# A change to a kernel

A Trainium2 kernel in raw Bass. Each change is traced through the code before it is run; then its result is given, and at the end why.

## The inputs

The reference program's inputs, by name, type and shape:

~~~text
x: float32 [8, 64, 256]
ctx_1024: float32 [8, 1601, 256]
L0_xattn_ln_gamma: float32 [256]
L0_xattn_ln_beta: float32 [256]
L0_xattn_w_q: float32 [256, 1024]
L0_xattn_w_kv: float32 [256, 2048]
L0_xattn_w_out: float32 [1024, 256]
L0_xattn_b_out: float32 [256]
L0_xattn_gate: float32 [1]
L0_attn_Wq: float32 [256, 512]
L0_attn_Wk: float32 [256, 512]
L0_attn_Wv: float32 [256, 512]
L0_attn_Wo: float32 [512, 256]
L0_attn_bo: float32 [256]
L0_ffn_W_router: float32 [256, 8]
L0_ffn_b_router: float32 [8]
L0_ffn_W1: float32 [8, 256, 1024]
L0_ffn_b1: float32 [8, 1024]
L0_ffn_W2: float32 [8, 1024, 256]
L0_ffn_b2: float32 [8, 256]
~~~

## The kernel

This version passes the check below. Parts that the changes do not touch are left out, as marked.

~~~python
from contextlib import ExitStack
import concourse.bass as bass
from concourse import mybir
# ... lines 4 to 9 stand in the diff
P = 128
B, Q, D = 8, 64, 256
S = 1601
H, DH = 16, 64
TOK = B * Q
MT = TOK // P
DT = D // P
TPB = H * Q // P
GT = 4
GW = GT * P
NG = B * TPB // GT
GPB = NG // B
SJ = (S + P - 1) // P
SL = S - (SJ - 1) * P
NSLOT = NG * SJ
CNW = 2 * D + 2
# ... lines 26 to 31 left out
PR = 4
LH, LD = 8, 64
HID = LH * LD
HP = HID // P
# ... lines 36 to 41 stand in the diff
SPREAD = CHAIN_AT[2] + CHAIN_LEN
LAST = dict(zip((2, 4, 6, 7, 8, 11, 12, 14), range(SPREAD - DRAIN, CHAIN_LEN - 1)))
W_HI_AT = SPREAD - 5
# ... lines 45 to 67 left out
def build(nc, x, ctx_n, ctx_t, gamma, beta, w_q, w_kt, w_v, w_out, b_out, gate, Wq, Wk, Wv, Wo, bo,
          W_router, b_router, W1, b1, W2, b2, out):
    with ExitStack() as es:
        def sb(name, shape, dt=F32):
            return es.enter_context(nc.sbuf_tensor(name, shape, dt))
# ... lines 73 to 78 stand in the diff
        bo_b = sb("bo_b", [P, D])
        tg = sb("tg", [P, 2])
        zero = sb("zero", [P, 1])
        mhalf = sb("mhalf", [P, 1])
        stats = sb("stats", [P, MT, 6])
        mv = sb("mv", [P, MT, 2])
        sd = sb("sd", [P, MT])
        rstd = sb("rstd", [P, MT])
        with nc.sbuf_tensor("stage_b", [P, 2, B, 2 * P], F32) as stage_b:
            pass
        with nc.sbuf_tensor("wv_sb", [P, DT, H * DH], F32) as wv_sb, \
                nc.sbuf_tensor("wout_sb", [P, TPB, D], F32) as wout_sb:
            pass
        h_hi = sb("h_hi", [P, FT, TOK], F32R)
        with nc.sbuf_tensor("wkt_sb", [P, TPB, D], F32) as wkt_sb:
            pass
        with nc.sbuf_tensor("oT", [P, TPB, TOK], F32) as oT:
            pass
        with nc.sbuf_tensor("stage_a", [P, 2, B, 2 * P], F32) as stage_a:
            pass
        h_lo = sb("h_lo", [P, FT, TOK], F32R)
# ... lines 100 to 103 left out
        b1_sb = sb("b1_sb", [P, NE, FT])
        b2_sb = sb("b2_sb", [NE, D])
        eidx = sb("eidx", [P, NE])
# ... lines 107 to 109 left out
        logit = sb("logit", [P, MT, NE])
        top = sb("top", [P, MT, 8])
        topi = sb("topi", [P, MT, 8], U32)
        topf = sb("topf", [P, MT, 2])
# ... lines 114 to 116 left out
        tw = sb("tw", [P, MT, 2])
        sel = sb("sel", [P, MT, NE])
        gw = sb("gw", [P, MT, NE])
        gwT = sb("gwT", [NE, TOK])
        score_scope = ExitStack()
        def ssb(name, shape):
            return score_scope.enter_context(nc.sbuf_tensor(name, shape, F32R))
# ... lines 124 to 129 left out
        def csb(name, shape):
            return chain_scope.enter_context(nc.sbuf_tensor(name, shape, F32))
        lw_sb = csb("lw_sb", [P, 3, DT, HID])
        ln_out = csb("ln_out", [P, 2, D])
        lnT = csb("lnT", [P, 2, DT, P])
        ke = csb("ke", [P, 2, HP, P])
        qe = csb("qe", [P, 2, HID])
# ... lines 137 to 145 stand in the diff
            pass
        lnT_hi = sb("lnT_hi", [P, DT, TOK], F32R)
        with nc.sbuf_tensor("cmax", [P, 2, GW], F32) as cmax:
            pass
        lnT_lo = sb("lnT_lo", [P, DT, TOK], F32R)
        mcol = sb("mcol", [P, GT])
        rsum = sb("rsum", [P, GT])
        with nc.sbuf_tensor("u_sb", [P, GT, D], F32) as u_sb:
            pass
        h_f = sb("h_f", [P, 2, TOK])
        with nc.sbuf_tensor("xnT", [P, DT, TOK], F32) as xnT:
# ... lines 157 to 159 left out
        def lsb(name, shape, dt=F32):
            return loop_scope.enter_context(nc.sbuf_tensor(name, shape, dt))
        cn = lsb("cn", [P, SJ, CNW], F32R)
        pro_scope = ExitStack()
        def psb(name, shape, dt=F32):
            return pro_scope.enter_context(nc.sbuf_tensor(name, shape, dt))
# ... lines 166 to 182 left out
        def tsb(name, shape, dt=F32):
            return tail.enter_context(nc.sbuf_tensor(name, shape, dt))
        w1_hi = tsb("w1_hi", [P, 2, DT, FF], F32R)
        w1_lo = tsb("w1_lo", [P, 2, DT, FF], F32R)
# ... lines 187 to 192 stand in the diff
        wps = es.enter_context(nc.psum_tensor("wps", [P, 2, 512], F32))
        trp = [sps[:, 0, :], sps[:, 1, :]]
        up, wp = wps[:, 0, :], wps[:, 1, :]
# ... lines 196 to 224 left out
        scores_ok = sem("scores_ok")
# ... lines 226 to 231 left out
        mbc_ok = sem("mbc_ok")
# ... lines 233 to 246 left out
        chain_dve = [sem(f"chain_dve{m}") for m in range(MT)]
# ... lines 248 to 251 left out
        b2_added = sem("b2_added")
        w1_in = [sem(f"w1_in{i}") for i in range(2)]
        w2_in = [sem(f"w2_in{i}") for i in range(2)]
        whi_ok = sem("whi_ok")
        w_ready = sem("w_ready")
        h_ok = sem("h_ok")
        hf_ok = sem("hf_ok")
        hh_ok = sem("hh_ok")
        hl_ok = sem("hl_ok")
        y_ok = sem("y_ok")
# ... lines 262 to 267 stand in the diff
        def fixed(v):
            return isinstance(v, int) and v <= 0
        def wait(eng, s, v):
            if not fixed(v):
                eng.wait_ge(s, v)
# ... lines 273 to 280 left out
        def w_quarter(s, part):
            if part < DT:
# ... lines 283 to 288 stand in the diff
            return (slice(0, (MT - 1) * P), slice((MT - 1) * P, TOK))[p]
        def small_h(f):
            return slice((f % (FT // 2)) * P, (f % (FT // 2) + 1) * P)
# ... lines 292 to 297 left out
        def hbank(f):
            return [trp[0], trp[1], up, wp][f % 4]
# ... lines 300 to 327 left out
        def _(sp):
# ... lines 329 to 367 left out
            def qk_stored():
                for i in range(STAGED):
                    sp.wait_ge(qk_out[i], 16 * (TPB // STAGED))
            def load_weights():
                sp.dma_start(wv_sb[:], w_v.rearrange("(t p) n -> p t n", p=P)).then_inc(tw_in, 16)
                sp.dma_start(wout_sb[:], w_out.rearrange("(t p) n -> p t n", p=P)).then_inc(tw_in, 16)
                sp.dma_start(wo_sb[:], Wo.rearrange("(t p) n -> p t n", p=P)).then_inc(tw_in, 16)
                sp.dma_start(wr_sb[:], W_router.rearrange("(t p) n -> p t n", p=P)).then_inc(tw_in, 16)
                sp.dma_start(br_b[:], b_router.partition_broadcast(P)).then_inc(tw_in, 16)
                sp.dma_start(bout_b[:], b_out.partition_broadcast(P)).then_inc(tw_in, 16)
                sp.dma_start(bo_b[:], bo.partition_broadcast(P)).then_inc(tw_in, 16)
# ... lines 379 to 389 stand in the diff
            for i in range(1, NPASS - 1):
                load_pass(i, 1)
            load_pass(NPASS - 1, NPASS - 1)
            sp.wait_ge(scores_ok, NSLOT)
# ... lines 394 to 410 stand in the diff
        def _(pool):
            steps = [0]
            def link(ins):
                steps[0] += 1
                ins.then_inc(pool_step, 1)
                pool.wait_ge(pool_step, steps[0])
# ... lines 417 to 422 stand in the diff
                last = pool.memset(cn[:, j, D:D + 2].bitcast(F32), 1.0)
            last.then_inc(ones_ok, 1)
            pool.iota(eidx[:], pattern=[[1, NE]], base=0, channel_multiplier=0,
                      allow_small_or_imprecise_dtypes=True).then_inc(eidx_ok, 1)
            def split(src, hi, lo, hi_count, done):
# ... lines 428 to 430 left out
                pool.tensor_tensor(hi, src, z.broadcast_to(tuple(src.shape)), ALU.add).then_inc(split_hi, 1)
                pool.wait_ge(split_hi, hi_count + 1)
                pool.tensor_tensor(lo, src, hi.bitcast(F32), ALU.subtract).then_inc(done, 1)
# ... lines 434 to 445 left out
                split_pass(i, 1)
            split_pass(NPASS - 1, NPASS - 1)
# ... lines 448 to 469 stand in the diff
            act.activation(sd[:], mv[:, :, 1], ACT.Sqrt).then_inc(sd_ok, 1)
            def q_high(t):
                act.wait_ge(pro_q, t + 1)
                act.activation(qT_hi[:, t, :], q_bank(t), ACT.Copy, scale=float(DH) ** -0.5).then_inc(pro_qh, 1)
# ... lines 474 to 538 left out
            def chain(m, o):
                r, bank = m % 2, chain_bank(m)
# ... lines 541 to 559 left out
                elif o == 7:
                    after_pe("QT")
                    act.activation(lqT[:, r, :, :].rearrange("p t q -> p (t q)"), bank,
                                   ACT.Copy).then_inc(chain_act[m], 1)
                elif o == 10:
                    after_pe("OT")
                    act.activation(lo_T[:, r, :, :].rearrange("p t q -> p (t q)"), bank,
                                   ACT.Copy).then_inc(chain_act[m], 1)
                elif o == 13:
# ... lines 569 to 572 left out
                    act.activation(lnT_hi[:, :, m * P:(m + 1) * P], ps, ACT.Copy).then_inc(chain_act[m], 1)
                    act.activation(lnT[:, r, :, :], ps, ACT.Copy).then_inc(chain_act[m], 1)
# ... lines 575 to 584 stand in the diff
                act.wait_ge(h_ok, p * FT + (f + 1))
                wait(act, hl_ok, p * FT + (f - 1))
                act.activation(h_f[:, f % 2, c], hbank(f)[:, c], ACT.Relu, bias=b1_ap(i, s, f)).then_inc(hf_ok, 1)
            act.wait_ge(tw_in, 16 * NTW)
            act.activation(tg[:, 1:2], tg[:, 0:1], ACT.Tanh).then_inc(tanh_ok, 1)
            for k in range(NSLOT, SPREAD):
                for m in chains_in(k, 1):
                    chain(m, k - CHAIN_AT[m])
                if k < DRAIN:
                    slot(0, k, k)
# ... lines 595 to 608 stand in the diff
                if f % (FT // 2) == 0:
                    act.wait_ge(h_ok, FT + (x + 1) * (FT // 2))
# ... lines 611 to 627 stand in the diff
            def step(ins):
                steps[0] += 1
# ... lines 630 to 637 left out
            dve.tensor_scalar(mv[:, :, 1], mv[:, :, 1], 1.0 + EPS, EPS + EPS * EPS, ALU.mult, ALU.add).then_inc(var_ok, 1)
# ... lines 639 to 744 left out
            def chain(m, o):
                r, bank = m % 2, chain_bank(m)
                x_m = x_sb[:, m, :]
# ... lines 748 to 751 left out
                def after(name):
                    dve.wait_ge(chain_dve[m], DVE_NO[name])
                def done(ins):
                    ins.then_inc(chain_dve[m], 1)
                def norm_stats(x_step, a, b):
                    after(x_step)
                    done(dve.bn_stats(stats[:, m, :], x_m))
                    after(a)
                    done(dve.bn_aggr(mv[:, m, :], stats[:, m, :]))
                    after(b)
# ... lines 762 to 769 stand in the diff
                    done(dve.tensor_reduce(lmax[:, m, w, :], heads(bank), AX.X, ALU.max))
                    after(a)
                    done(dve.tensor_tensor(heads(buf), heads(bank),
# ... lines 773 to 813 left out
                elif o == 13:
                    after_act("lnT2")
                    cols = slice(m * P, (m + 1) * P)
                    if m == 0:
                        dve.wait_ge(mbc_ok, NG)
                    done(dve.tensor_tensor(lnT_lo[:, :, cols], bank[:, 0:D].rearrange("p (t q) -> p t q", q=P),
                                           lnT_hi[:, :, cols].bitcast(F32), ALU.subtract))
                elif o == 14:
# ... lines 822 to 824 left out
                    done(dve.max(top[:, m, :], logit[:, m, :]))
                    after("top")
                    done(dve.tensor_tensor(tdiff[:, m:m + 1], top[:, m, 1:2], top[:, m, 0:1], ALU.subtract))
# ... lines 828 to 833 stand in the diff
                    after("1+e")
                    done(dve.reciprocal(tw[:, m, 0:1], tsum[:, m:m + 1]))
                    after("w0")
                    done(dve.tensor_tensor(tw[:, m, 1:2], tw[:, m, 0:1], texp[:, m:m + 1], ALU.mult))
                    after("w1")
                    done(dve.tensor_scalar(gw[:, m, :], eidx[:], topf[:, m, 0:1], tw[:, m, 0:1],
                                           ALU.is_equal, ALU.mult))
                    done(dve.tensor_scalar(sel[:, m, :], eidx[:], topf[:, m, 1:2], tw[:, m, 1:2],
# ... lines 842 to 847 stand in the diff
                if isinstance(i, int):
                    return gw[:, m, i * 2 + s:i * 2 + s + 1]
                return gw[:].rearrange("p m e -> p (m e)")[:, bass.ds(i * 2 + (m * NE + s), 1)]
            def split_h(p, f):
                c = h_cols(p)
                dve.wait_ge(hf_ok, p * FT + (f + 1))
                wait(dve, y_ok, p * FT + (f + 1 - FT))
                dve.tensor_copy(h_hi[:, f, c], h_f[:, f % 2, c]).then_inc(hh_ok, 1)
                dve.wait_ge(hh_ok, p * FT + (f + 1))
                dve.tensor_tensor(h_lo[:, f, c], h_f[:, f % 2, c], h_hi[:, f, c].bitcast(F32),
                                  ALU.subtract).then_inc(hl_ok, 1)
            def add_y(i, s, p, last=False):
                for m in tiles(p):
                    dve.wait_ge(y_ok, p * FT + (m + 1) * FT // MT if last else (p + 1) * FT)
                    dve.scalar_tensor_tensor(out=x_sb[:, m, :], in0=scp[:, m, 0:D], scalar=gate_ap(i, s, m),
                                             in1=x_sb[:, m, :], op0=ALU.mult, op1=ALU.add).then_inc(y_stage, 1)
                    dve.wait_ge(y_stage, tile_no(p, m) + 1)
                    dve.scalar_tensor_tensor(out=x_sb[:, m, :], in0=scp[:, m, D:2 * D], scalar=gate_ap(i, s, m),
                                             in1=x_sb[:, m, :], op0=ALU.mult, op1=ALU.add).then_inc(yc_ok, 1)
            for k in range(NSLOT, SPREAD):
                for m in chains_in(k, 1):
                    chain(m, k - CHAIN_AT[m])
                if k < DRAIN:
# ... lines 871 to 881 stand in the diff
                src = h_f[:, x, :].rearrange("p (f q) -> p f q", q=P)
                dve.tensor_copy(h_hi[:, fs, c], src).then_inc(hh_ok, FT // 2)
                dve.wait_ge(hh_ok, FT + (x + 1) * (FT // 2))
                dve.tensor_tensor(h_lo[:, fs, c], src, h_hi[:, fs, c].bitcast(F32),
                                  ALU.subtract).then_inc(hl_ok, FT // 2)
            chain(MT - 1, 15)
            dve.wait_ge(gates_pe, 1)
            dve.tensor_copy(gwT[:], hbank(3)[0:NE, :]).then_inc(gwT_ok, 1)
            add_y(0, 0, 0)
            dve.wait_ge(gates_pe, 2)
            dve.wait_ge(yc_ok, MT - 1)
            for x in range(2):
                dve.tensor_tensor(x_sb[:, 2 * x:2 * x + 2, :], x_sb[:, 2 * x:2 * x + 2, :],
# ... lines 895 to 910 stand in the diff
            for m in range(MT):
                pe.wait_ge(xn_ok, m + 1)
# ... lines 913 to 967 left out
            def times_context(i, u):
# ... lines 969 to 972 left out
                for t in range(GT):
# ... lines 974 to 979 left out
                    hi, lo = pt_hi[0:rows(j), r, cols], pt_lo[0:rows(j), r, cols]
# ... lines 981 to 1045 left out
            def chain(m, o):
# ... lines 1047 to 1052 left out
                def done(ins):
                    ins.then_inc(chain_pe[m], 1)
# ... lines 1055 to 1097 left out
                elif o in (8, 9):
# ... lines 1099 to 1104 left out
                    for t in range(HP):
                        for hr in head_rows:
                            h = slice(t * P + hr.start, t * P + hr.stop)
                            n0 = (b * HP + t) * LD
# ... lines 1109 to 1119 left out
                elif o == 11:
                    after_act("lo_T")
                    for t in range(HP):
                        ins = pe.matmul(bank[:, 0:D], lo_T[:, r, t, :], wo_sb[:, t, :],
                                        start=t == 0, stop=t == HP - 1)
                    done(ins)
# ... lines 1126 to 1132 stand in the diff
                    after_dve("lnT_lo")
                    for dt in range(DT):
                        ins = pe.matmul(bank[:, 0:NE], lnT[:, r, dt, :], wr_sb[:, dt, :],
                                        start=dt == 0, stop=dt == DT - 1)
                    done(ins)
            def h_tile(s, p, f, e):
                if f == 0:
                    pe.wait_ge(w_ready, e * 4 + DT)
                if isinstance(p, int) and p == 0:
                    if f == 0:
                        for m in tiles(0):
                            pe.wait_ge(chain_dve[m], DVE_NO["logit"])
                wait(pe, hf_ok, p * FT + (f - 3))
                c, n = h_cols(p), 0
                for dt in range(DT):
                    for w, v in ((w1_hi, lnT_hi), (w1_hi, lnT_lo), (w1_lo, lnT_hi)):
                        ins = pe.matmul(hbank(f)[:, c], w[:, s, dt, f * P:(f + 1) * P], v[:, dt, c],
                                        start=n == 0, stop=n == 5)
                        n += 1
                ins.then_inc(h_ok, 1)
            def y_tile(s, p, f, e):
                if f == 0:
                    pe.wait_ge(w_ready, (e + 1) * 4)
                pe.wait_ge(hl_ok, p * FT + (f + 1))
                for m in tiles(p):
                    if f == 0 and not (isinstance(p, int) and p < 2):
                        wait(pe, yc_ok, tile_no(p, m) - (MT - 1))
                    ms = slice(m * P, (m + 1) * P)
                    pe.matmul(scp[:, m, :], h_hi[:, f, ms], w2_sp[:, s, f, :], start=f == 0, stop=False)
# ... lines 1162 to 1172 stand in the diff
                if k < DRAIN:
                    slot(0, k, k)
                for m in chains_in(k, 0):
                    chain(m, k - CHAIN_AT[m])
            for n in range(2 * FT):
# ... lines 1178 to 1186 stand in the diff
                c, n = h_cols(1), 0
                for dt in range(DT):
                    for w, v in ((w1_hi, lnT_hi), (w1_hi, lnT_lo), (w1_lo, lnT_hi)):
                        ins = pe.matmul(hbank(f // (FT // 2))[:, small_h(f)], w[:, 0, dt, f * P:(f + 1) * P],
                                        v[:, dt, c], start=n == 0, stop=n == 5)
# ... lines 1192 to 1197 stand in the diff
            pe.wait_ge(chain_dve[MT - 1], DVE_NO["gw"])
# ... lines 1199 to 1241 stand in the diff
    from concourse.bass_utils import run_bass_kernel_spmd
    a = {k: np.asarray(v) for k, v in inputs.items()}
    inner = H * DH
# ... lines 1245 to 1273 left out
~~~

## The check

Each version is built for the chip and then run in the instruction-level simulator with its race detector on. The run must end, and the outputs must be finite and agree with the reference within bounds. A version can fail by a data race, a semaphore race, a deadlock, NaN or inf, wrong values, a read of memory that it has not written, or a refusal by the build. The simulator fills memory that was never written with NaN and refuses most reads of bytes that still belong to an earlier tile. The race detector takes semaphore waits and drains, with what follows from them, as order. Queue order serves between TensorE's matmuls and transposes, except in the row-tile case below; on another engine it does not order a compute instruction's write after an earlier compute instruction's read, whatever the distance. It also counts as data races, when nothing orders them, two engines on one PSUM bank and 32-partition quadrant, reads included; two matmuls from different row tiles of one tiling mode into one bank and quadrant; and two Pool instructions in which different Q7 cores both read or both write the same 16 partitions, the cores being counted from each operand's start partition. A wait on an engine's compute instruction covers its earlier compute instructions. Most reads of SBUF or PSUM bytes last written under another tensor's name are refused, padding included.

## Change 1, to the kernel above

~~~diff
--- before.py
+++ after.py
@@ -4,6 +4,7 @@
 F32 = mybir.dt.float32
 F32R = mybir.dt.float32r
 U32 = mybir.dt.uint32
+I32 = mybir.dt.int32
 ALU = mybir.AluOpType
 ACT = mybir.ActivationFunctionType
 AX = mybir.AxisListType
@@ -36,6 +37,12 @@
 NE, FF = 8, 1024
 FT = FF // P
 EPS = 1e-5
+TK = 2 * P
+NOV = 3
+NZ = NE - 1 + NOV
+NU = NZ + 1
+ROWS = NE * TOK
+ZERO_AT = 2 * SJ + 3
 DRAIN = (NG + 1) * SJ + V_O + 1
 CHAIN_AT = [NSLOT, NSLOT + 5, NSLOT + 15, DRAIN]
 CHAIN_LEN = 16
@@ -73,6 +80,9 @@
         def sem(name):
             return es.enter_context(nc.semaphore(name))
         qk_dram = nc.dram_tensor("qk_scratch", (B * TPB, P, DT * P), F32, kind="Internal").ap()
+        xg_dram = nc.dram_tensor("xg_scratch", (ROWS, D), F32, kind="Internal").ap()
+        yg_dram = nc.dram_tensor("yg_scratch", (ROWS, D), F32, kind="Internal").ap()
+        zrow = sb("zrow", [P, P])
         x_sb = sb("x_sb", [P, MT, D])
         ident = sb("ident", [P, P])
         bout_b = sb("bout_b", [P, D])
@@ -137,9 +147,19 @@
         kn = csb("kn", [P, 2, HID])
         v_sb = csb("v_sb", [P, 2, HID])
         cbd = csb("cbd", [P, 2, 2, HP, LD])
+        xln = csb("xln", [P, MT, D])
+        before_it = csb("before_it", [P, P])
+        all_ones = csb("all_ones", [P, P])
         lqT = ke
         lo_T = qe[:].rearrange("p r (t q) -> p r t q", q=P)
         chain_scope.close()
+        sparse_scope = ExitStack()
+        def zsb(name, shape, dt=F32):
+            return sparse_scope.enter_context(nc.sbuf_tensor(name, shape, dt))
+        xg_sb = zsb("xg_sb", [P, 2, 2, D])
+        ybuf = zsb("ybuf", [P, 2, 2, D])
+        ytok = zsb("ytok", [P, MT, 2, D])
+        sparse_scope.close()
         for n, size in enumerate((DT * S, DT * S, 2 * DT * GW, 2 * DT * GW)):
             sb(f"score_place{n}", [P, size])
         with nc.sbuf_tensor("raw", [P, RR, DT, P], F32) as raw:
@@ -187,6 +207,23 @@
         w2_sp = tsb("w2_sp", [P, 2, FT, 2 * D], F32R)
         w1_raw = tsb("w1_raw", [P, 2, DT, FF])
         w2_raw = tsb("w2_raw", [P, 2, FT, D])
+        tsb("under_p", [P, (SJ * CNW + 2 * SJ * GW + 2 * GW + 2 * PR * GW) - (6 * DT * FF + 6 * FT * D)])
+        onehot = tsb("onehot", [P, MT, 2, NE])
+        cnt = tsb("cnt", [P, MT, NE])
+        pos = tsb("pos", [P, MT, NE])
+        both = tsb("both", [P, MT, 2, NE])
+        slotf = tsb("slotf", [P, MT, 2])
+        slot_i = tsb("slot_i", [P, MT, 2], I32)
+        tw2 = tsb("tw2", [P, MT, 2])
+        tri = tsb("tri", [P, NE, NE])
+        trio = tsb("trio", [P, NE, NE])
+        counted = tsb("counted", [P, NE, NE])
+        overe = tsb("overe", [P, NE])
+        overi = tsb("overi", [P, NE])
+        pick = tsb("pick", [P, NOV, NE])
+        unit_f = tsb("unit_f", [P, NOV])
+        unit_i = tsb("unit_i", [P, NOV], I32)
+        b1_over = tsb("b1_over", [P, NOV, FT])
         tail.close()
         sps = es.enter_context(nc.psum_tensor("sps", [P, 2, 512], F32))
         scp = es.enter_context(nc.psum_tensor("scp", [P, GT, 512], F32))
@@ -262,6 +299,23 @@
         y_stage = sem("y_stage")
         yc_ok = sem("yc_ok")
         stored = sem("stored")
+        zero_ok = sem("zero_ok")
+        zeroed = sem("zeroed")
+        mats_ok = sem("mats_ok")
+        rank_ok = sem("rank_ok")
+        route = sem("route")
+        scattered = sem("scattered")
+        over_ok = sem("over_ok")
+        b1_in = sem("b1_in")
+        xg_in = [sem(f"xg_in{i}") for i in range(2)]
+        xt_pe = sem("xt_pe")
+        xt_hi_ok = sem("xt_hi_ok")
+        xt_lo_ok = sem("xt_lo_ok")
+        ya_ok = sem("ya_ok")
+        yb_ok = sem("yb_ok")
+        yg_out = [sem(f"yg_out{i}") for i in range(2)]
+        gathered = [sem(f"gathered{m}") for m in range(MT)]
+        add_ok = sem("add_ok")
         head_rows = (slice(0, Q), slice(Q, P))
         def chains_in(k, odd):
             return [m for m in range(odd, MT, 2) if 0 <= k - CHAIN_AT[m] < CHAIN_LEN]
@@ -283,6 +337,14 @@
                 return w1_raw[:, s, part, :], w1_hi[:, s, part, :], w1_lo[:, s, part, :]
             fs = slice((part - DT) * FT // 2, (part - DT + 1) * FT // 2)
             return w2_raw[:, s, fs, :], w2_sp[:, s, fs, 0:D], w2_sp[:, s, fs, D:2 * D]
+        xT_hi = lnT_hi[:].rearrange("p t (r q) -> p r t q", r=2)
+        xT_lo = lnT_lo[:].rearrange("p t (r q) -> p r t q", r=2)
+        def unit_done(w):
+            return 16 if w == 0 else 16 + FT * w
+        def low_count(w):
+            return 4 * (w + 1)
+        def b1_unit(w, f):
+            return b1_sb[:, w, f:f + 1] if w < NE else b1_over[:, w - NE, f:f + 1]
         def h_cols(p):
             if not isinstance(p, int) or p >= 2:
                 return slice(0, TOK)
@@ -379,11 +441,20 @@
                 sp.dma_start(tg[:, 0:1], gate.partition_broadcast(P)).then_inc(tw_in, 16)
                 sp.dma_start(b1_sb[:], b1).then_inc(tw_in, 16)
                 sp.dma_start(b2_sb[:], b2).then_inc(tw_in, 16)
+            def clear_rows():
+                sp.wait_ge(zero_ok, 1)
+                for dst, n in ((xg_dram, ROWS // P), (yg_dram[0:TOK, :], TOK // P)):
+                    v = dst.rearrange("(n p) d -> p n d", p=P)
+                    for h in range(DT):
+                        sp.dma_start(v[:, :, h * P:(h + 1) * P],
+                                     zrow[:].unsqueeze(1).broadcast_to((P, n, P))).then_inc(zeroed, 16)
             def load_pass(i, of):
                 for u in range(PASS):
                     if of == 0 and u == SJ:
                         qk_stored()
                         load_weights()
+                    if of == 0 and u == ZERO_AT:
+                        clear_rows()
                     for job in slot_jobs(of * PASS + u):
                         load_job(shift(job, -of), i)
             load_pass(0, 0)
@@ -394,17 +465,51 @@
             for i, w in ((1, Wk), (0, Wq), (2, Wv)):
                 sp.dma_start(lw_sb[:, i, :, :], w.rearrange("(t p) n -> p t n", p=P)).then_inc(lw_in, 16)
             sp.wait_ge(pv_ok, NSLOT)
-            def load_expert(e, i, s):
-                wait(sp, w_ready, (i * 2 + s - 1) * 4)
-                sp.dma_start(w1_raw[:, s, :, :], W1[e].rearrange("(t p) n -> p t n", p=P)).then_inc(w1_in[s], 16)
-                sp.dma_start(w2_raw[:, s, :, :], W2[e].rearrange("(t p) n -> p t n", p=P)).then_inc(w2_in[s], 16)
-            load_expert(0, 0, 0)
-            load_expert(1, 0, 1)
-            for i in range(1, NE // 2):
-                load_expert(i * 2, i, 0)
-                load_expert(i * 2 + 1, i, 1)
+            over_e = []
+            def rows_of(z):
+                if z < NE - 1:
+                    r0 = (z + 1) * TOK
+                else:
+                    r0 = over_e[z - (NE - 1)] * TOK + TK
+                return bass.ds(r0, TK)
+            def load_unit(w):
+                s = w % 2
+                if w >= 2:
+                    sp.wait_ge(w_ready, low_count(w - 2))
+                if w == NE:
+                    sp.wait_ge(over_ok, OVER_NO["unit"])
+                    for i in range(NOV):
+                        over_e.append(sp.value_load(unit_i[0:1, i:i + 1], min_val=0, max_val=NE - 1))
+                        sp.dma_start(b1_over[:, i, :], b1[:, bass.ds(over_e[i], 1), :]).then_inc(b1_in, 16)
+                e = bass.ds(w if w < NE else over_e[w - NE], 1)
+                sp.dma_start(w1_raw[:, s, :, :],
+                             W1[e, :, :].rearrange("o (t p) n -> p (o t) n", p=P)).then_inc(w1_in[s], 16)
+                sp.dma_start(w2_raw[:, s, :, :],
+                             W2[e, :, :].rearrange("o (t p) n -> p (o t) n", p=P)).then_inc(w2_in[s], 16)
+            def load_x(z):
+                if z == 0:
+                    sp.wait_ge(scattered, 16 * 2 * MT)
+                if z >= 2:
+                    sp.wait_ge(xt_pe, z - 1)
+                sp.dma_start(xg_sb[:, z % 2, :, :],
+                             xg_dram[rows_of(z), :].rearrange("(a p) d -> p a d", p=P)).then_inc(xg_in[z % 2], 16)
+            def store_y(z):
+                sp.wait_ge(yb_ok, z + 1)
+                sp.dma_start(yg_dram[rows_of(z), :].rearrange("(a p) d -> p a d", p=P),
+                             ybuf[:, z % 2, :, :]).then_inc(yg_out[z % 2], 16)
+            load_unit(0)
+            load_unit(1)
+            load_unit(2)
+            load_x(0)
+            load_x(1)
+            for z in range(NZ):
+                if z + 3 < NU:
+                    load_unit(z + 3)
+                if z + 2 < NZ:
+                    load_x(z + 2)
+                store_y(z)
             for m in range(MT):
-                sp.wait_ge(yc_ok, (NE - 1) * MT + m + 1)
+                sp.wait_ge(add_ok, 2 * (m + 1))
                 sp.dma_start(out[P * m:P * (m + 1), :], x_sb[:, m, :]).then_inc(stored, 16)
             sp.wait_ge(stored, 16 * MT)
         @block.gpsimd
@@ -417,6 +522,7 @@
             link(pool.memset(ident[:], 0.0))
             link(pool.memset(zero[:], 0.0))
             link(pool.memset(mhalf[:], -0.5))
+            pool.memset(zrow[:], 0.0).then_inc(zero_ok, 1)
             pool.affine_select(out=ident[:], in_=ident[:], compare_op=ALU.not_equal, fill=1.0, base=0,
                                pattern=[[-1, P]], channel_multiplier=1).then_inc(ident_ok, 1)
             for j in range(SJ):
@@ -448,22 +554,50 @@
             def chain_rstd(m, which):
                 pool.wait_ge(chain_dve[m], DVE_NO[("eps1", "eps2")[which - 1]])
                 pool.tensor_tensor(rstd[:, m:m + 1], mv[:, m, 1:2], mhalf[:], ALU.pow).then_inc(chain_pool[m], 1)
-            def low_weights(i, s, part):
-                raw_w, hi, lo = w_quarter(s, part)
-                pool.wait_ge(whi_ok, (i * 2 + s) * 4 + part + 1)
+            def low_weights(w, part):
+                raw_w, hi, lo = w_quarter(w % 2, part)
+                pool.wait_ge(whi_ok, w * 4 + part + 1)
                 pool.tensor_tensor(lo, raw_w, hi.bitcast(F32), ALU.subtract).then_inc(w_ready, 1)
+            def scatter(m):
+                if m == 0:
+                    pool.wait_ge(zeroed, 16 * 2 * DT)
+                pool.wait_ge(route, ROUTE_NO["slot_b" if m == MT - 1 else "slot_a"])
+                pool.wait_ge(chain_dve[m], DVE_NO["ln2"])
+                for j in range(2):
+                    pool.indirect_dma_start(
+                        xg_dram, bass.IndirectOffsetOnAxis(slot_i[:, m, j:j + 1], 0),
+                        xln[:, m, :], None).then_inc(scattered, 16)
+            def gather(m):
+                for j in range(2):
+                    pool.indirect_dma_start(
+                        ytok[:, m, j, :], None, yg_dram,
+                        bass.IndirectOffsetOnAxis(slot_i[:, m, j:j + 1], 0)).then_inc(gathered[m], 16)
+            pool.wait_ge(scores_ok, NSLOT)
+            link(pool.memset(all_ones[:], 1.0))
+            pool.affine_select(out=before_it[:], in_=all_ones[:], compare_op=ALU.is_gt, fill=0.0, base=0,
+                               pattern=[[1, P]], channel_multiplier=-1).then_inc(mats_ok, 1)
             for m, which in ((0, 1), (1, 1), (0, 2), (2, 1), (1, 2), (3, 1), (2, 2)):
                 chain_rstd(m, which)
+            pool.wait_ge(mbc_ok, NG)
+            pool.iota(trio[:], pattern=[[1, NE], [-1, NE]], base=1, channel_multiplier=0,
+                      allow_small_or_imprecise_dtypes=True).then_inc(mats_ok, 1)
             for part in range(4):
-                low_weights(0, 0, part)
-            low_weights(0, 1, 0)
+                low_weights(0, part)
+            low_weights(1, 0)
             chain_rstd(3, 2)
-            for part in range(1, 4):
-                low_weights(0, 1, part)
-            for i in range(1, NE // 2):
-                for s in range(2):
-                    for part in range(4):
-                        low_weights(i, s, part)
+            for m in range(MT - 1):
+                scatter(m)
+            low_weights(1, 1)
+            scatter(MT - 1)
+            for part in range(2, 4):
+                low_weights(1, part)
+            for w in range(2, NU):
+                for part in range(4):
+                    low_weights(w, part)
+            for i in range(2):
+                pool.wait_ge(yg_out[i], 16 * (NZ // 2))
+            for m in range(MT):
+                gather(m)
         @block.scalar
         def _(act):
             act.wait_ge(var_ok, 1)
@@ -575,10 +709,12 @@
                 elif o == 15:
                     after_dve("diff")
                     act.activation(texp[:, m:m + 1], tdiff[:, m:m + 1], ACT.Exp).then_inc(chain_act[m], 1)
-            def high_weights(i, s, part):
+            def high_weights(w, part):
+                s = w % 2
                 raw_w, hi, _ = w_quarter(s, part)
-                act.wait_ge(w1_in[s] if part < DT else w2_in[s], 16 * (i + 1))
-                wait(act, y_ok, (i * 2 + s) * FT if not (isinstance(i, int) and i == 0) else 0)
+                act.wait_ge(w1_in[s] if part < DT else w2_in[s], 16 * (w // 2 + 1))
+                if w >= 2:
+                    act.wait_ge(y_ok, unit_done(w - 2))
                 act.activation(hi, raw_w, ACT.Copy).then_inc(whi_ok, 1)
             def relu(i, s, p, f):
                 c = h_cols(p)
@@ -595,14 +731,14 @@
                 for m in chains_in(k, 0):
                     chain(m, k - CHAIN_AT[m])
                 if k - W_HI_AT in range(4):
-                    high_weights(0, 0, k - W_HI_AT)
+                    high_weights(0, k - W_HI_AT)
             for n in range(2 * FT):
                 if n < FT:
                     relu(0, 0, 0, n)
                 if n in LAST:
                     chain(MT - 1, LAST[n])
                 if n % 4 == 2:
-                    high_weights(0, 1, n // 4)
+                    high_weights(1, n // 4)
             chain(MT - 1, 15)
             for f in range(FT):
                 x = f // (FT // 2)
@@ -611,17 +747,34 @@
                     act.wait_ge(hl_ok, FT)
                 act.activation(h_f[:, x, small_h(f)], hbank(x)[:, small_h(f)], ACT.Relu,
                                bias=b1_ap(0, 0, f)).then_inc(hf_ok, 1)
-            def experts(i, s, nxt):
+            def take_xt(z):
+                act.wait_ge(xt_pe, z + 1)
+                act.wait_ge(h_ok, FT * max(2, z + 1))
+                act.activation(xT_hi[:, z % 2, :, :], scp[:, 2 * (z % 2), :].rearrange("p (t q) -> p t q", t=DT),
+                               ACT.Copy).then_inc(xt_hi_ok, 1)
+            def take_y(z):
+                act.wait_ge(y_ok, unit_done(z + 1))
+                if z >= 2:
+                    act.wait_ge(yg_out[z % 2], 16 * (z // 2))
+                b0 = 2 * (z % 2)
+                act.activation(ybuf[:, z % 2, :, :], scp[:, b0:b0 + 2, 0:D], ACT.Copy).then_inc(ya_ok, 1)
+            def relu_z(z, f):
+                p = z + 2
+                act.wait_ge(h_ok, p * FT + (f + 1))
+                act.wait_ge(hl_ok, p * FT + (f - 1))
+                act.activation(h_f[:, f % 2, 0:TK], hbank(f)[:, 0:TK], ACT.Relu,
+                               bias=b1_unit(z + 1, f)).then_inc(hf_ok, 1)
+            take_xt(0)
+            for z in range(NZ):
+                if z == NE - 1:
+                    act.wait_ge(b1_in, 16 * NOV)
                 for f in range(FT):
-                    relu(i, s, i * 2 + (s + 1), f)
-                    if f % 2 and nxt:
-                        high_weights(*nxt, f // 2)
-            experts(0, 1, (1, 0))
-            for i in range(1, NE // 2 - 1):
-                experts(i, 0, (i, 1))
-                experts(i, 1, (i + 1, 0))
-            experts(NE // 2 - 1, 0, (NE // 2 - 1, 1))
-            experts(NE // 2 - 1, 1, None)
+                    relu_z(z, f)
+                    if f % 2 and z + 2 < NU:
+                        high_weights(z + 2, f // 2)
+                if z + 1 < NZ:
+                    take_xt(z + 1)
+                take_y(z)
         @block.vector
         def _(dve):
             steps = [0]
@@ -762,8 +915,8 @@
                     done(dve.tensor_scalar(mv[:, m, 1:2], mv[:, m, 1:2], EPS, None, ALU.add))
                 def normalised(which):
                     dve.wait_ge(chain_pool[m], which)
-                    done(dve.tensor_scalar(ln_out[:, r, :], x_m, mv[:, m, 0:1], rstd[:, m:m + 1],
-                                           ALU.subtract, ALU.mult))
+                    dst = ln_out[:, r, :] if which == 1 else xln[:, m, :]
+                    done(dve.tensor_scalar(dst, x_m, mv[:, m, 0:1], rstd[:, m:m + 1], ALU.subtract, ALU.mult))
                 def heads(ap):
                     return ap.rearrange("p (b n) -> p b n", n=LD)
                 def minus_row_max(w, buf, a):
@@ -828,6 +981,11 @@
                     done(dve.max_index(topi[:, m, :], top[:, m, :], logit[:, m, :]))
                     after("index")
                     done(dve.tensor_copy(topf[:, m, :], topi[:, m, 0:2]))
+                    after("topf")
+                    for j in range(2):
+                        done(dve.tensor_scalar(onehot[:, m, j, :], eidx[:], topf[:, m, j:j + 1], None, ALU.is_equal))
+                    after("oh1")
+                    done(dve.tensor_tensor(cnt[:, m, :], onehot[:, m, 0, :], onehot[:, m, 1, :], ALU.add))
                 elif o == 15:
                     after_act("exp_diff")
                     done(dve.tensor_scalar(tsum[:, m:m + 1], texp[:, m:m + 1], 1.0, None, ALU.add))
@@ -842,6 +1000,8 @@
                                            ALU.is_equal, ALU.mult))
                     after("sel")
                     done(dve.tensor_tensor(gw[:, m, :], gw[:, m, :], sel[:, m, :], ALU.add))
+                    done(dve.scalar_tensor_tensor(out=tw2[:, m, :], in0=topf[:, m, :], scalar=0.0, in1=tw[:, m, :],
+                                                  op0=ALU.is_gt, op1=ALU.mult))
             dve.wait_ge(tanh_ok, 1)
             dve.wait_ge(eidx_ok, 1)
             def gate_ap(i, s, m):
@@ -871,11 +1031,50 @@
                     slot(0, k, k)
                 for m in chains_in(k, 0):
                     chain(m, k - CHAIN_AT[m])
+            def routes(m0, m1, x):
+                def after(name):
+                    dve.wait_ge(route, ROUTE_NO[f"{name}_{x}"])
+                n = m1 - m0
+                bank = (scp[:, 0, :] if m0 == 0 else hbank(2))[:, 0:n * NE].rearrange("p (m e) -> p m e", e=NE)
+                dve.wait_ge(rank_ok, 1 if m0 == 0 else 2)
+                dve.scalar_tensor_tensor(out=pos[:, m0:m1, :], in0=eidx[:].unsqueeze(1).broadcast_to((P, n, NE)),
+                                         scalar=float(TOK), in1=bank, op0=ALU.mult, op1=ALU.add).then_inc(route, 1)
+                after("pos")
+                dve.tensor_tensor(both[:, m0:m1, :, :], onehot[:, m0:m1, :, :],
+                                  pos[:, m0:m1, :].unsqueeze(2).broadcast_to((P, n, 2, NE)), ALU.mult).then_inc(route, 1)
+                after("both")
+                dve.tensor_reduce(slotf[:, m0:m1, :], both[:, m0:m1, :, :], AX.X, ALU.add).then_inc(route, 1)
+                after("sum")
+                dve.tensor_copy(slot_i[:, m0:m1, :], slotf[:, m0:m1, :]).then_inc(route, 1)
             for n in range(2 * FT):
                 if n < FT:
                     split_h(0, n)
                 if n in LAST:
                     chain(MT - 1, LAST[n])
+                if n == 5:
+                    routes(0, MT - 1, "a")
+            routes(MT - 1, MT, "b")
+            def over_done(ins):
+                ins.then_inc(over_ok, 1)
+            def after_over(name):
+                dve.wait_ge(over_ok, OVER_NO[name])
+            dve.wait_ge(mats_ok, 2)
+            over_done(dve.tensor_scalar(tri[:], trio[:], 0.0, None, ALU.is_gt))
+            over_done(dve.scalar_tensor_tensor(out=overe[:], in0=hbank(2)[:, NE:2 * NE], scalar=float(TK), in1=eidx[:],
+                                               op0=ALU.is_gt, op1=ALU.mult))
+            after_over("overe")
+            over_done(dve.scalar_tensor_tensor(out=counted[:], in0=overe[:].unsqueeze(1).broadcast_to((P, NE, NE)),
+                                               scalar=0.0, in1=tri[:], op0=ALU.is_gt, op1=ALU.mult))
+            after_over("counted")
+            over_done(dve.tensor_reduce(overi[:], counted[:], AX.X, ALU.add))
+            after_over("overi")
+            for i in range(NOV):
+                over_done(dve.scalar_tensor_tensor(out=pick[:, i, :], in0=overi[:], scalar=float(i + 1), in1=overe[:],
+                                                   op0=ALU.is_equal, op1=ALU.mult))
+            after_over("pick2")
+            over_done(dve.tensor_reduce(unit_f[:], pick[:], AX.X, ALU.add))
+            after_over("unitf")
+            over_done(dve.tensor_copy(unit_i[:], unit_f[:]))
             for x in range(2):
                 dve.wait_ge(hf_ok, FT + (x + 1) * (FT // 2))
                 fs, c = slice(x * (FT // 2), (x + 1) * (FT // 2)), h_cols(1)
@@ -895,16 +1094,38 @@
                                   hbank(2 + x).rearrange("p (m d) -> p m d", d=D), ALU.add).then_inc(b2_added, 1)
             dve.wait_ge(b2_added, 2)
             add_y(0, 0, 1)
-            def expert(i, s):
+            def split_z(z, f):
+                p = z + 2
+                dve.wait_ge(hf_ok, p * FT + (f + 1))
+                dve.wait_ge(y_ok, p * FT + (f + 1 - FT))
+                dve.tensor_copy(h_hi[:, f, 0:TK], h_f[:, f % 2, 0:TK]).then_inc(hh_ok, 1)
+                dve.wait_ge(hh_ok, p * FT + (f + 1))
+                dve.tensor_tensor(h_lo[:, f, 0:TK], h_f[:, f % 2, 0:TK], h_hi[:, f, 0:TK].bitcast(F32),
+                                  ALU.subtract).then_inc(hl_ok, 1)
+            def xt_low(z):
+                dve.wait_ge(xt_hi_ok, z + 1)
+                dve.tensor_tensor(xT_lo[:, z % 2, :, :], scp[:, 2 * (z % 2), :].rearrange("p (t q) -> p t q", t=DT),
+                                  xT_hi[:, z % 2, :, :].bitcast(F32), ALU.subtract).then_inc(xt_lo_ok, 1)
+            def finish_y(z):
+                b0 = 2 * (z % 2)
+                dve.wait_ge(ya_ok, z + 1)
+                dve.tensor_tensor(ybuf[:, z % 2, :, :], ybuf[:, z % 2, :, :], scp[:, b0:b0 + 2, D:2 * D],
+                                  ALU.add).then_inc(yb_ok, 1)
+            xt_low(0)
+            for z in range(NZ):
                 for f in range(FT):
-                    split_h(i * 2 + (s + 1), f)
-                add_y(i, s, i * 2 + (s + 1), isinstance(i, int) and i * 2 + s == NE - 1)
-            expert(0, 1)
-            for i in range(1, NE // 2 - 1):
-                expert(i, 0)
-                expert(i, 1)
-            expert(NE // 2 - 1, 0)
-            expert(NE // 2 - 1, 1)
+                    split_z(z, f)
+                if z + 1 < NZ:
+                    xt_low(z + 1)
+                finish_y(z)
+            dve.wait_ge(yc_ok, MT)
+            for m in range(MT):
+                dve.wait_ge(gathered[m], 32)
+                for j in range(2):
+                    if j == 1:
+                        dve.wait_ge(add_ok, 2 * m + 1)
+                    dve.scalar_tensor_tensor(out=x_sb[:, m, :], in0=ytok[:, m, j, :], scalar=tw2[:, m, j:j + 1],
+                                             in1=x_sb[:, m, :], op0=ALU.mult, op1=ALU.add).then_inc(add_ok, 1)
         @block.tensor
         def _(pe):
             pe.wait_ge(ident_ok, 1)
@@ -1126,7 +1347,7 @@
                 elif o == 13:
                     after_dve("ln2")
                     for dt in range(DT):
-                        ins = pe.transpose(bank[:, dt * P:(dt + 1) * P], ln_out[:, r, dt * P:(dt + 1) * P], ident[:])
+                        ins = pe.transpose(bank[:, dt * P:(dt + 1) * P], xln[:, m, dt * P:(dt + 1) * P], ident[:])
                     done(ins)
                 elif o == 14:
                     after_act("lnT2")
@@ -1162,11 +1383,23 @@
                     ins = pe.matmul(scp[:, m, 0:D], h_lo[:, f, ms], w2_sp[:, s, f, 0:D],
                                     start=False, stop=f == FT - 1)
                 ins.then_inc(y_ok, 1)
-            def expert(i, s):
-                for f in range(FT):
-                    h_tile(s, i * 2 + (s + 1), f, i * 2 + s)
-                for f in range(FT):
-                    y_tile(s, i * 2 + (s + 1), f, i * 2 + s)
+            def rank(m):
+                bank = scp[:, 0, m * NE:(m + 1) * NE] if m < MT - 1 else hbank(2)[:, 0:NE]
+                for before in range(m):
+                    pe.matmul(bank, all_ones[:], cnt[:, before, :], start=before == 0, stop=False)
+                return pe.matmul(bank, before_it[:], cnt[:, m, :], start=m == 0, stop=True)
+            def first_ranks():
+                pe.wait_ge(mats_ok, 1)
+                for m in range(MT - 1):
+                    pe.wait_ge(chain_dve[m], DVE_NO["cnt"])
+                    ins = rank(m)
+                ins.then_inc(rank_ok, 1)
+            def last_rank():
+                pe.wait_ge(chain_dve[MT - 1], DVE_NO["cnt"])
+                rank(MT - 1)
+                for m in range(MT):
+                    ins = pe.matmul(hbank(2)[:, NE:2 * NE], all_ones[:], cnt[:, m, :], start=m == 0, stop=m == MT - 1)
+                ins.then_inc(rank_ok, 1)
             for k in range(NSLOT, SPREAD):
                 for m in chains_in(k, 1):
                     chain(m, k - CHAIN_AT[m])
@@ -1178,9 +1411,13 @@
                 if n < FT:
                     h_tile(0, 0, n, 0)
                 else:
+                    if n == FT:
+                        pe.wait_ge(route, ROUTE_NO["pos_a"])
                     y_tile(0, 0, n - FT, 0)
                 if n in LAST:
                     chain(MT - 1, LAST[n])
+                if n == 2:
+                    first_ranks()
             pe.wait_ge(hf_ok, FT)
             pe.wait_ge(chain_dve[MT - 1], DVE_NO["lnT_lo"])
             for f in range(FT):
@@ -1192,6 +1429,8 @@
                         n += 1
                 if f % (FT // 2) == FT // 2 - 1:
                     ins.then_inc(h_ok, FT // 2)
+                if f == FT // 2 - 1:
+                    last_rank()
             pe.wait_ge(chain_dve[MT - 1], DVE_NO["logit"])
             for f in range(FT):
                 y_tile(0, 1, f, 0)
@@ -1199,43 +1438,69 @@
             for m in range(MT):
                 ins = pe.transpose(hbank(3)[0:NE, m * P:(m + 1) * P], gw[:, m, :], ident[:])
             ins.then_inc(gates_pe, 1)
-            pe.wait_ge(hf_ok, 2 * FT)
-            h_tile(1, 2, 0, 1)
+            pe.wait_ge(over_ok, OVER_NO["overe"])
+            pe.wait_ge(route, ROUTE_NO["pos_b"])
             pe.wait_ge(gwT_ok, 1)
             for m in range(MT):
                 ins = pe.matmul(hbank(2 + m // 2)[:, m % 2 * D:(m % 2 + 1) * D], gwT[:, m * P:(m + 1) * P], b2_sb[:],
                                 start=True, stop=True)
             ins.then_inc(gates_pe, 1)
-            h_tile(1, 2, 1, 1)
-            pe.wait_ge(b2_added, 2)
-            for f in range(2, FT):
-                h_tile(1, 2, f, 1)
-            for f in range(FT):
-                y_tile(1, 2, f, 1)
-            for i in range(1, NE // 2 - 1):
-                expert(i, 0)
-                expert(i, 1)
-            expert(NE // 2 - 1, 0)
-            for f in range(FT):
-                h_tile(1, NE, f, NE - 1)
-            pe.wait_ge(w_ready, NE * 4)
-            for m in range(MT):
-                pe.wait_ge(yc_ok, (NE - 1) * MT + m - (MT - 1))
-                ms = slice(m * P, (m + 1) * P)
+            def transpose_x(z):
+                pe.wait_ge(xg_in[z % 2], 16 * (z // 2 + 1))
+                if z < 2:
+                    pe.wait_ge(yc_ok, 2 * (z + 1))
+                else:
+                    pe.wait_ge(yb_ok, z - 1)
+                for dt in range(DT):
+                    for a in range(2):
+                        n0 = (dt * 2 + a) * P
+                        ins = pe.transpose(scp[:, 2 * (z % 2), n0:n0 + P],
+                                           xg_sb[:, z % 2, a, dt * P:(dt + 1) * P], ident[:])
+                ins.then_inc(xt_pe, 1)
+            def h_z(z, f):
+                if f == 0:
+                    pe.wait_ge(w_ready, low_count(z) + DT)
+                    pe.wait_ge(xt_lo_ok, z + 1)
+                pe.wait_ge(hf_ok, (z + 2) * FT + (f - 3))
+                n = 0
+                for dt in range(DT):
+                    for w, v in ((w1_hi, xT_hi), (w1_hi, xT_lo), (w1_lo, xT_hi)):
+                        ins = pe.matmul(hbank(f)[:, 0:TK], w[:, (z + 1) % 2, dt, f * P:(f + 1) * P],
+                                        v[:, z % 2, dt, :], start=n == 0, stop=n == 5)
+                        n += 1
+                ins.then_inc(h_ok, 1)
+            def y_z(z, f):
+                if f == 0:
+                    pe.wait_ge(w_ready, low_count(z + 1))
+                pe.wait_ge(hl_ok, (z + 2) * FT + (f + 1))
+                s = (z + 1) % 2
+                for a in range(2):
+                    b = 2 * (z % 2) + a
+                    ms = slice(a * P, (a + 1) * P)
+                    pe.matmul(scp[:, b, :], h_hi[:, f, ms], w2_sp[:, s, f, :], start=f == 0, stop=False)
+                    ins = pe.matmul(scp[:, b, 0:D], h_lo[:, f, ms], w2_sp[:, s, f, 0:D],
+                                    start=False, stop=f == FT - 1)
+                ins.then_inc(y_ok, 1)
+            pe.wait_ge(hf_ok, 2 * FT)
+            transpose_x(0)
+            for z in range(NZ):
                 for f in range(FT):
-                    if m == 0:
-                        pe.wait_ge(hl_ok, NE * FT + f + 1)
-                    pe.matmul(scp[:, m, :], h_hi[:, f, ms], w2_sp[:, 1, f, :], start=f == 0, stop=False)
-                    ins = pe.matmul(scp[:, m, 0:D], h_lo[:, f, ms], w2_sp[:, 1, f, 0:D],
-                                    start=False, stop=f == FT - 1)
-                ins.then_inc(y_ok, FT // MT)
+                    if z == 0 and f == 2:
+                        pe.wait_ge(b2_added, 2)
+                    h_z(z, f)
+                if z + 1 < NZ:
+                    transpose_x(z + 1)
+                for f in range(FT):
+                    y_z(z, f)
 NTW = 10
 def number(names):
     return {name: n + 1 for n, name in enumerate(names.split())}
 PE_NO = number("O T1 K Q V KT QT C0 C1 OT Y T2 R")
 ACT_NO = number("lnT exp_k exp_q v kn lqT lo_T lnT_hi lnT2 exp_diff")
 DVE_NO = number("o+b x1 stats1 aggr1 eps1 ln1 kmax ksub qmax qsub ksum krec kmul qsum qrec qmul cbd "
-                "y+b x2 stats2 aggr2 eps2 ln2 lnT_lo logit top diff index topf 1+e w0 w1 gw0 sel gw")
+                "y+b x2 stats2 aggr2 eps2 ln2 lnT_lo logit top diff index topf oh0 oh1 cnt 1+e w0 w1 gw0 sel gw tw2")
+ROUTE_NO = number("pos_a both_a sum_a slot_a pos_b both_b sum_b slot_b")
+OVER_NO = number("tri overe counted overi pick0 pick1 pick2 unitf unit")
 def kernel(**inputs):
     import numpy as np
     import concourse.bacc as bacc
~~~

### Trace

1. Hunks, in order.
   - Constants: TK=256, NOV=3, NZ=10, NU=11, ROWS=4096, ZERO_AT=29, I32.
   - New DRAM `xg_dram`, `yg_dram`; new SBUF `zrow`. Chain scope gains `xln`, `before_it`, `all_ones`. A sparse scope over the same bytes holds `xg_sb`, `ybuf`, `ytok`. Tail routing tiles sit above `under_p`.
   - New semaphores, and helpers `unit_done`, `low_count`, `b1_unit`.
   - SP: `clear_rows`, `load_unit`, `load_x`, `store_y`, and final stores on `add_ok`.
   - Pool: `zrow`, matrices, `scatter`, `gather`, weights by unit.
   - ACT: `take_xt`, `relu_z`, `take_y`.
   - DVE: one-hots, `cnt`, `tw2`, `routes`, the overflow choice, `split_z`, `xt_low`, `finish_y`, the final adds.
   - PE: `xln` transposes, ranks in scp bank 0 and `hbank(2)`, `transpose_x`, `h_z`, `y_z`. The number tables are extended.

2. Does the chain region still fit its places? In bytes: `lw_sb` 12288, `ln_out` 2048, `lnT` 2048, five tensors of 4096 (`ke`, `qe`, `kn`, `v_sb`, `cbd`) 20480, `xln` 4096, and two of 512: 41984. The `score_place` tensors take (3202+3202+2048+2048)*4 = 42000, so it fits by at least 16. The sparse scope is 4096+4096+8192 = 16384, lying over `lw_sb`, `ln_out` and `lnT`. `load_x(0)` waits `scattered` 128, which follows the last tile's rank and so its chain through `cnt`. `under_p` is 25114-24576 = 538 words. The total over SBUF cannot be formed from the printed lines.

3. Do the new counts agree? `DVE_NO` inserts `oh0 oh1 cnt` after `topf`, in the order of the new `done` calls, and `tw2` last. `ROUTE_NO` puts slot_a at 4 and slot_b at 8. `OVER_NO["unit"]` is 9, matching tri, overe, counted, overi, three picks, unitf and unit.

4. Rank: `before_it` keeps 1 where q-p > 0, so the matmul counts earlier tokens, and `all_ones` adds earlier tiles. `pos` is 512e+rank. First ranks use scp bank 0; `y_tile(0,0,0)` waits `ROUTE_NO["pos_a"]`, closing the DVE read. Last rank uses `hbank(2)` after `hf_ok` FT, so its relu reads are over. The b2 matmuls wait `over_ok` 2 and pos_b 5. Each DVE instruction here has at most one PSUM tensor input.

5. Can the start deadlock? PE issues `first_ranks` after n=2; cnt of tiles 0 to 2 is at chain step 14, before that loop. DVE runs `routes(0, 3)` after n=5; PE needs it at n=8. Pool's `scatter(3)` needs slot_b, whose rank follows half of the second h pass. Pool has already finished `low_weights(0)`, which `y_tile(0,0)` needs, and DVE reaches `routes(...,"b")` with no wait on scatter. No cycle appears. Whether PASS exceeds 29, so that `clear_rows` is issued, lies on a left-out line.

6. Unit pipeline. z=0: `transpose_x(0)` waits `yc_ok` 2, so banks 0 and 1 are free; z=1 waits 4; z=2 waits `yb_ok` 1, after both readers of banks 0 and 1. `y_z(z)` overwrites the transposed bank only after `h_z` waited `xt_lo_ok`. `take_xt(z)` waits `h_ok` 8*max(2,z+1), which ends the reads by `h_z(z-2)`. For z=2 the `h_hi` rewrite waits `y_ok` 32+f+1-8, so the previous unit has used column group f. Middle trip z=5: SP's `load_unit(8)` waits `w_ready` 28 (unit 6, converted during z=4) and `over_ok` 9, both reachable. Last trip z=9: `y_z` waits `w_ready` 44 = 11*4. No stall is found.

7. Weight buffers: `high_weights(w)` waits `unit_done(w-2)`: 16, then 24 for w=3, the end of `y_z(0)`. The low part follows by `whi_ok`. `load_unit(w)` waits `low_count(w-2)`, so raw bytes are consumed. One load per semaphore is in flight.

8. Unwritten DRAM? All of `xg_dram` and `yg_dram` rows 0 to 511 are cleared; scatter waits `zeroed` 64 for four DMAs. Every expert 1 to 7 gets its first 256 rows of `yg_dram` from units z=0 to 6, and overflow rows from z=7 to 9. Of 1024 picks at most three experts can exceed 256, so NOV is sufficient. Expert 0 rows are gathered with `tw2` 0. Gather waits 80 on each of `yg_out`, five stores each.

9. What do z=7 to 9 address when fewer than three experts overflow? `pick` is then zero and `unit_i` is 0, so `rows_of` gives `0 * TOK + TK`: rows 256 to 511. With 1024 picks over eight experts, the mean is 128, so under an ordinary router most or all three units fall on expert 0. Reads of `xg_dram` there are harmless, but `store_y(7)`, `store_y(8)` and `store_y(9)` all write `yg_dram` rows 256 to 511.

10. Is store 7 ordered before store 8? SP issues store 8 after `sp.wait_ge(yb_ok, 9)`. That comes from `finish_y(8)`, after `take_y(8)`, which waits `yg_out[0]` at 64: stores 0, 2, 4, 6. Store 7 increments `yg_out[1]`, first awaited at 64 by `take_y(9)`, later than `take_y(8)`. The loads between issue on `xt_pe` and `w_ready` only. So nothing orders completion of store 7 before store 8 writes. Store 9 follows store 7, but not store 8. Does the shared queue help? The Trainium skill's DMA page says two DMAs on the same engine and queue are not ordered and that the completion semaphore is the order available. Both write the same values (same expert, same rows), so the result would be right, but an unordered write pair remains. With one overflowing expert, stores 8 and 9 collide; only two or three overflowing experts other than expert 0 avoid it.

11. Other places: `b1_over[:, i, :]` is [P, 8] against a [P, 1, 8] source; equal element counts, and how the builder treats the shapes is not shown. The final adds wait `gathered[m]` 32 and `add_ok` 2m+1, and output waits 2(m+1); these agree. Scatter rows are distinct.

12. Weighing: the pipeline and values appear sound. The fault found is the pair of unordered DRAM writes by the padding units, present on every schedule unless at least two experts other than expert 0 overflow. The forecast is a data race on `yg_dram`, with the doubt that the inputs' routing, and how the detector treats register-addressed DRAM rows, are not shown.

Verdict before the run: it fails with a data race (chance of passing: 41 in 100).

### Result

The version failed with a data race.

~~~text
RaceCondition: Single-core race (core 0)
WRITE(yg_scratch) without proper synchronization with prior op WRITE(yg_scratch) that updates yg_out1 to 64, but this WRITE only waited on yg_out1 >= 48. Both are SDMA packets (numbered per (queue, engine) ring, over the whole run, in the order their producers registered them): prior is packets on HWDGE queue of SP (qSPDynamicHW) engines 0,1,2,3,4,5,6,7,8,9,10,11,12,13,14,15 (#339 on engine 0); current is packets on HWDGE queue of SP (qSPDynamicHW) engines 0,1,2,3,4,5,6,7,8,9,10,11,12,13,14,15 (#340 on engine 0): same ring (engine 0), but no packet from #339 up to (not including) #340 carries  [cut]
Prior Instruction I-776 :  SP DMACopy wait:S[yb_ok]>=8 out=[dt.float32@yg_scratch_set:R[SP_tmp_734][[256, 128], [32768, 2], [1, 256]], R64[SP_bcreg1_lo:SP_bcreg1_hi]] in=[dt.float32@ybuf_set+512:[[1024, 128], [256, 2], [1, 256]], R64[SP_bcreg1_lo:SP_bcreg1_hi]] queue=qSPDynamicHW mode=Copy oob_is_err=True cce_op=AluOpType.bypass single_packet=False ant_dge_precooked=True  update:S[yg_out1]+=16
Current Instruction I-778 :  SP DMACopy wait:S[yb_ok]>=9 out=[dt.float32@yg_scratch_set:R[SP_tmp_753][[256, 128], [32768, 2], [1, 256]], R64[SP_bcreg1_lo:SP_bcreg1_hi]] in=[dt.float32@ybuf_set:[[1024, 128], [256, 2], [1, 256]], R64[SP_bcreg1_lo:SP_bcreg1_hi]] queue=qSPDynamicHW mode=Copy oob_is_err=True cce_op=AluOpType.bypass single_packet=False ant_dge_precooked=True  update:S[yg_out0]+=16
~~~

## Trying a fix

Steps 9 and 10 found this. I-776 is store 7 (`yb_ok` 8, raising `yg_out1` to 64); I-778 is store 8 (`yb_ok` 9), covered only to 48. Stores 8 and 9 each need their predecessor's completion; waiting in `store_y` mends both pairs. The message is cut.

~~~diff
--- before.py
+++ after.py
@@ -496,4 +496,6 @@
             def store_y(z):
                 sp.wait_ge(yb_ok, z + 1)
+                if z >= NE:
+                    sp.wait_ge(yg_out[(z - 1) % 2], 16 * ((z - 1) // 2 + 1))
                 sp.dma_start(yg_dram[rows_of(z), :].rearrange("(a p) d -> p a d", p=P),
                              ybuf[:, z % 2, :, :]).then_inc(yg_out[z % 2], 16)
~~~

Store 8 now waits for `yg_out[1]` at 64 and store 9 for `yg_out[0]` at 80, the full counts of stores 7 and 8, so all writes to rows 256 to 511 are ordered. Both counts come from stores already issued, so no cycle arises. Space and increments do not change. The remaining risk is a fault first reached in the last stores, the gathers or the final adds, whose waits agree as printed. Chance of passing: 87 in 100.

The patched version passed the check.

The run confirms that ordering stores 7, 8 and 9 clears the check; nothing later in the gathers or final adds failed. The patched version was not run on a chip. The patch cures the fault. It gives up the overlap of stores 8 and 9 with the store before each, also when overflowing experts give them separate rows. Giving the padding units separate scratch rows through `rows_of` is another place to mend.

## Why change 1 failed

The deciding rule is the one that step 10 takes from the Trainium skill's DMA page: a wait on the first DMA's full completion count orders two DMA writes to the same bytes, their common queue does not. Before the change no scratch rows carried expert outputs: `add_y` summed them into `x_sb`, and each store to `out` had its own rows.

On the printed code a chip would likely still give the right values (not run): colliding units hold the same expert on the same rows, so the bytes are identical, `gather` waits for all ten stores, and `tw2` is 0 for expert 0.

The trace in hindsight. Step 10, resting on step 9's rows, decided it. One phrase of step 10 is false: "The loads between issue on `xt_pe` and `w_ready` only". No load stands between store 7 and store 8: at z=8, z + 3 = 11 is not below NU = 11 and z + 2 = 10 is not below NZ = 10.

The result answers step 12's doubt about register-addressed rows in part: such writes are checked, but the message prints registers and does not show whether row by row. That no expert from 1 to 7 overflowed in the run is likely. The patched version keeps the `b1_over` copy of step 11, so the builder accepts its shapes. The `PASS` doubt in step 5 rested on a left-out line; the 16 bytes in step 2 recount correctly from the summed sizes.

To carry over. When a change gives padding units a default register-held address, list which units can share it, and check that each store to rows shared with an earlier store is ordered after that store's completion, as by a wait for its full completion count, made by the issuing engine or reached through a chain of waits, and not only after its own source buffer is ready.
